# A change to a kernel

A Trainium2 kernel in Tile for eight cores. Each change is traced through the code before it is run; then its result is given, and at the end why.

## The inputs

From the reference program:

~~~python
kernel_name = 'mk_flamingo_gated_d2_seqx_r8_3512eb'
~~~

The reference program's inputs, by name, type and shape, before any split over the cores:

~~~text
x: bfloat16 [16, 128, 128]
ctx_1024: bfloat16 [16, 128, 128]
g_xattn: bfloat16 [2]
g_ffn: bfloat16 [2]
L0_xattn_w_q: bfloat16 [128, 128]
L0_xattn_b_q: bfloat16 [128]
L0_xattn_w_k: bfloat16 [128, 128]
L0_xattn_b_k: bfloat16 [128]
L0_xattn_w_v: bfloat16 [128, 128]
L0_xattn_b_v: bfloat16 [128]
L0_xattn_w_o: bfloat16 [128, 128]
L0_xattn_b_o: bfloat16 [128]
L0_ffn_gate_w: bfloat16 [128, 64]
L0_ffn_shared_gate_w: bfloat16 [128, 1]
L0_ffn_shared_gate_up_w: bfloat16 [128, 512]
L0_ffn_shared_down_w: bfloat16 [256, 128]
L0_ffn_expert_gate_up_w: bfloat16 [64, 128, 128]
L0_ffn_expert_down_w: bfloat16 [64, 64, 128]
L1_xattn_Wq: bfloat16 [128, 128]
L1_xattn_bq: bfloat16 [128]
L1_xattn_Wk: bfloat16 [128, 128]
L1_xattn_bk: bfloat16 [128]
L1_xattn_Wv: bfloat16 [128, 128]
L1_xattn_bv: bfloat16 [128]
L1_xattn_Wo: bfloat16 [128, 128]
L1_xattn_bo: bfloat16 [128]
L1_ffn_W: bfloat16 [128, 128]
L1_ffn_b: bfloat16 [128]
L1_ffn_V_r: bfloat16 [128, 32]
L1_ffn_C: bfloat16 [128, 32]
~~~

## The kernel

This version passes the check below.

~~~python
import numpy as np
import ml_dtypes
import concourse.bass as bass
import concourse.tile as tile
from concourse import mybir
BF = mybir.dt.bfloat16
F32 = mybir.dt.float32
U32 = mybir.dt.uint32
AF = mybir.ActivationFunctionType
ALU = mybir.AluOpType
AX = mybir.AxisListType
EPS = 1e-5
CS = float(1.0 / np.sqrt(8.0))
B3 = ("core_a", "core_b", "hbm")
def input_shard_spec():
    return {"x": (B3, None, None), "ctx_1024": (B3, None, None)}
def _consts():
    ident = np.eye(128, dtype=np.float32)
    upper = np.triu(np.ones((128, 128), np.float32))
    ones = np.ones((128, 128), np.float32)
    head = (np.arange(128)[:, None] // 16 == np.arange(8)[None, :]).astype(np.float32)
    return np.concatenate([ident, upper, ones, head], axis=1)
def kernel(tc, ins, outs):
    nc = tc.nc
    out = outs[0]
    mm = nc.tensor.matmul
    pools = []
    def pool(cm):
        pools.append(cm)
        return cm.__enter__()
    const = pool(tc.sbuf_pool(name="const", bufs=1))
    work = pool(tc.sbuf_pool(name="work", bufs=2))
    psum = pool(tc.psum_pool(name="psum", bufs=2))
    def ps(shape, dt, tag, name):
        return psum.tile(shape, dt, tag=tag, bufs={"s": 2, "t": 2, "m": 4}[tag], name=name)
    cf = _consts()
    consts_d = nc.inline_tensor(cf.astype(ml_dtypes.bfloat16), name="k_consts")
    rank_np = -(np.arange(8)[None, :] < np.arange(8)[:, None]).astype(np.float32)
    rank_d = nc.inline_tensor(rank_np, name="k_rank")
    def load(eng, name, shape, src):
        t = const.tile(shape, BF, name=name)
        eng.dma_start(out=t[:], in_=src)
        return t
    x = load(nc.sync, "x", [128, 2, 128], ins["x"].rearrange("b s d -> s b d"))
    cst = load(nc.scalar, "cst", [128, cf.shape[1]], consts_d[:])
    ctxt = load(nc.sync, "ctxt", [128, 2, 128], ins["ctx_1024"].rearrange("b s d -> s b d"))
    ident = cst[:, 0:128]
    upper_ones = cst[:, 128:384]
    headm = cst[:, 384:392]
    names = [dict(zip("qkvo", ("w_q", "w_k", "w_v", "w_o"))), dict(zip("qkvo", ("Wq", "Wk", "Wv", "Wo")))]
    bnames = [dict(zip("qkvo", ("b_q", "b_k", "b_v", "b_o"))), dict(zip("qkvo", ("bq", "bk", "bv", "bo")))]
    W = {}
    rows = {}
    brow = const.tile([1, 4, 128], BF, name="brow")
    def loadw(eng, n, l):
        W[n, l] = load(eng, f"w{n}{l}", [128, 128], ins[f"L{l}_xattn_{names[l][n]}"][:, :])
    def loadb(eng, n, l):
        src = ins[f"L{l}_xattn_{bnames[l][n]}"][:]
        if n in "qk":
            k = "qk".index(n) + 2 * l
            eng.dma_start(out=brow[:, k, :], in_=src.unsqueeze(0))
            rows[n, l] = brow[:, k, :]
        else:
            rows[n, l] = load(eng, f"b{n}{l}", [128, 128], src.partition_broadcast(128))
    loadw(nc.scalar, "k", 0)
    loadb(nc.sync, "k", 0)
    loadw(nc.sync, "q", 0)
    loadb(nc.sync, "q", 0)
    gt = const.tile([128, 4], BF, name="gt")
    nc.sync.dma_start(out=gt[:, 0:2], in_=ins["g_xattn"][:].partition_broadcast(128))
    loadw(nc.sync, "v", 0)
    loadb(nc.sync, "v", 0)
    nc.sync.dma_start(out=gt[:, 2:4], in_=ins["g_ffn"][:].partition_broadcast(128))
    loadw(nc.sync, "o", 0)
    loadb(nc.sync, "o", 0)
    wg = const.tile([128, 65], BF, name="wg")
    nc.sync.dma_start(out=wg[:, 0:64], in_=ins["L0_ffn_gate_w"][:, :])
    nc.sync.dma_start(out=wg[:, 64:65], in_=ins["L0_ffn_shared_gate_w"][:, :])
    wgu = const.tile([128, 2, 64, 64], BF, name="wgu")
    def load_gu(c):
        for k2 in range(2):
            nc.sync.dma_start(
                out=wgu[:, k2, 16 * c : 16 * c + 16, :],
                in_=ins["L0_ffn_expert_gate_up_w"][16 * c : 16 * c + 16, :, 64 * k2 : 64 * k2 + 64].rearrange(
                    "e h f -> h e f"
                ),
            )
    for n in "kq":
        loadw(nc.sync, n, 1)
        loadb(nc.sync, n, 1)
    wsgu = load(nc.sync, "wsgu", [128, 512], ins["L0_ffn_shared_gate_up_w"][:, :])
    load_gu(0)
    load_gu(1)
    wsd = load(nc.sync, "wsd", [128, 2, 128], ins["L0_ffn_shared_down_w"].rearrange("(c p) h -> p c h", p=128))
    pid = nc.sync.partition_id()
    rmask = const.tile([64, 8], F32, name="rmask")
    nc.sync.dma_start(out=rmask[:], in_=rank_d[bass.ds(pid, 1), :].flatten().partition_broadcast(64))
    load_gu(2)
    for n in "vo":
        loadw(nc.sync, n, 1)
        loadb(nc.sync, n, 1)
    load_gu(3)
    wd = const.tile([128, 16, 2, 128], BF, name="wd")
    wdv = ins["L0_ffn_expert_down_w"].rearrange("(q e) (i r) h -> (e i) q (r h)", e=4, r=2)
    for c in range(2):
        nc.sync.dma_start(
            out=wd[:, 8 * c : 8 * c + 8].rearrange("p q r h -> p q (r h)"), in_=wdv[:, 8 * c : 8 * c + 8, :]
        )
    wf = load(nc.sync, "wf", [128, 128], ins["L1_ffn_W"][:, :])
    vr = load(nc.sync, "vr", [128, 32], ins["L1_ffn_V_r"][:, :])
    cr = load(nc.sync, "cr", [128, 32], ins["L1_ffn_C"][:, :])
    bf = load(nc.sync, "bf", [128, 128], ins["L1_ffn_b"][:].partition_broadcast(128))
    def ct(shape, dt, name):
        return const.tile(shape, dt, name=name)
    mhalf = ct([128, 2], F32, "mhalf")
    wpad = [ct([128, 2, 2, 8, 16], BF, f"wpad{l}") for l in range(2)]
    bpad = [ct([128, 2, 2, 8, 16], BF, f"bpad{l}") for l in range(2)]
    mpad = ct([128, 2, 2, 8, 16], BF, "mpad")
    v1 = [ct([128, 2, 16, 9], BF, f"v1_{l}") for l in range(2)]
    onesb = ct([128, 256], BF, "onesb")
    headm32 = ct([128, 8], F32, "headm32")
    identf = ct([128, 128], F32, "identf")
    wgf = ct([128, 65], F32, "wgf")
    tg = ct([128, 4], F32, "tg")
    tgbo = [ct([128, 128], F32, f"tgbo{l}") for l in range(2)]
    tgbf = ct([128, 128], F32, "tgbf")
    xp = ct([128, 2, 128], F32, "xp")
    x1 = ct([128, 2, 128], F32, "x1")
    x2 = ct([128, 2, 128], F32, "x2")
    x2p = ct([128, 2, 128], F32, "x2p")
    x3 = ct([128, 2, 128], F32, "x3")
    ctxT = ct([128, 256], BF, "ctxT")
    qT = [ct([128, 2, 2, 128], BF, f"qT{l}") for l in range(2)]
    kTm = [ct([128, 8, 2, 256], BF, f"kTm{l}") for l in range(2)]
    kTp = [ct([128, 2, 256], BF, f"kTp{l}") for l in range(2)]
    vec, act, pl_ = nc.vector, nc.scalar, nc.gpsimd
    wz = ct([128, 512], BF, "wz")
    def zero(t):
        vec.memset(t[:].rearrange("p b g i d -> p (b g i d)").bitcast(U32), 0)
    def warm(n):
        for _ in range(n):
            pd = ps([128, 512], F32, "t", "pd")
            mm(pd[:], wz[:, 0:128], wz[:], start=True, stop=True)
    def stats(xt, mv, ve, name):
        st = work.tile([128, 6], F32, tag="st", bufs=4, name=f"st_{name}")
        vec.bn_stats(st[:], xt)
        vec.bn_aggr(mv, st[:])
        if ve is not None:
            vec.tensor_scalar(ve, mv[:, 1:2], EPS, None, ALU.add)
    def stat_tiles(name):
        return ct([128, 2, 2], F32, f"mv_{name}"), ct([128, 2], F32, f"ve_{name}"), ct([128, 2], F32, f"rs_{name}")
    def power(rs, ve, n):
        pl_.tensor_tensor(rs, ve, mhalf[:, 0:n], ALU.pow)
    def normed(xt, mv, rs, dt, name):
        xn = work.tile([128, 128], dt, tag=f"xn{'b' if dt == BF else 'f'}", bufs=4, name=f"xn_{name}")
        vec.tensor_scalar(xn[:], xt, mv[:, 0:1], rs, ALU.subtract, ALU.mult)
        return xn
    def tr(dst, src, tag="m", eng=None):
        pt = ps([src.shape[-1], 128], BF, tag, "pt")
        nc.tensor.transpose(pt[:], src, ident)
        if eng is vec:
            vec.tensor_copy(dst, pt[:])
        else:
            act.copy(dst, pt[:])
    def pad_row(l, n, eng):
        f = eng.copy if eng is act else eng.tensor_copy
        a = "qk".index(n)
        f(bpad[l][0:1, a, :, :, 0:8], rows[n, l].rearrange("p (g i d) -> p g i d", g=2, i=8))
    def pad_w(n):
        vec.tensor_copy(
            wpad[0][:, "qk".index(n), :, :, 0:8], W[n, 0][:].rearrange("p (g i d) -> p g i d", g=2, i=8)
        )
    def k_proj(l, g):
        pk = ps([128, 256], F32, "m", "pk")
        mm(pk[:], wpad[l][:, 1, g].rearrange("p i d -> p (i d)"), ctxT[:], start=True, stop=False)
        mm(pk[:], bpad[l][:, 1, g].rearrange("p i d -> p (i d)"), onesb[:], start=False, stop=True)
        return pk
    def v_proj(l, b):
        pv = ps([128, 16, 8], F32, "m", "pv")
        mm(pv[:], ctxT[:, 128 * b : 128 * b + 128], W["v", l][:], start=True, stop=True)
        vec.tensor_tensor(
            v1[l][:, b, :, 0:8], pv[:], rows["v", l][:].rearrange("p (h d) -> p h d", d=8), ALU.add
        )
    def q_proj(l, b, xn):
        xnT = work.tile([128, 128], BF, tag="xnT", bufs=2, name="xnT")
        tr(xnT[:], xn[:])
        for g in range(2):
            pq = ps([128, 128], F32, "m", "pq")
            mm(pq[:], wpad[l][:, 0, g].rearrange("p i d -> p (i d)"), xnT[:], start=True, stop=False)
            mm(pq[:], bpad[l][:, 0, g].rearrange("p i d -> p (i d)"), onesb[:, 0:128], start=False, stop=True)
            act.mul(qT[l][:, b, g, :], pq[:], CS)
    units = [(0, 0), (0, 1), (1, 0), (1, 1)]
    class Attn:
        def __init__(self, l, xres, xo):
            self.l, self.xres, self.xo = l, xres, xo
            self.po, self.qm, self.pT, self.sm, self.st = {}, {}, {}, {}, {}
        def S(self, k):
            b, g = units[k // 2]
            hh = k % 2
            sm = ps([128, 4, 128], F32, "s", "sm")
            mm(
                sm[:],
                qT[self.l][:, b, g, :],
                kTm[self.l][:, 4 * hh : 4 * hh + 4, g, 128 * b : 128 * b + 128],
                start=True,
                stop=True,
            )
            self.sm[k] = sm
        def X(self, k):
            b, g = units[k // 2]
            hh = k % 2
            vec.tensor_reduce(mpad[:, b, g, 4 * hh : 4 * hh + 4, 8:9], self.sm[k][:], AX.X, ALU.max, negate=True)
        def M(self, u):
            b, g = units[u]
            pq = ps([128, 128], F32, "m", "pqm")
            mm(pq[:], ident, qT[self.l][:, b, g, :], start=True, stop=False)
            mm(pq[:], mpad[:, b, g].rearrange("p i d -> p (i d)"), ident, start=False, stop=True)
            self.pq = pq
        def Q(self, u):
            self.qm[u] = work.tile([128, 128], BF, tag="qm", bufs=3, name="qm")
            act.copy(self.qm[u][:], self.pq[:])
        def T(self, k):
            b, g = units[k // 2]
            st = ps([128, 4, 128], F32, "t", "st")
            for i in range(4):
                mm(
                    st[:, i, :],
                    kTm[self.l][:, 4 * (k % 2) + i, g, 128 * b : 128 * b + 128],
                    self.qm[k // 2][:],
                    start=True,
                    stop=True,
                )
            self.st[k] = st
        def E(self, k):
            self.pT[k] = work.tile([128, 4, 128], BF, tag="pT", bufs=3, name="pT")
            act.activation(self.pT[k][:], self.st[k][:], AF.Exp)
        def A(self, k):
            b, g = units[k // 2]
            if b not in self.po:
                self.po[b] = ps([128, 16, 9], F32, "m", f"po{b}")
            for i in range(4):
                h = 8 * g + 4 * (k % 2) + i
                mm(self.po[b][:, h, :], self.pT[k][:, i, :], v1[self.l][:, b, h, :], start=True, stop=True)
        def F(self, b):
            po = self.po[b]
            rc = work.tile([128, 16, 1], F32, tag="rc", name="rc")
            vec.reciprocal(rc[:], po[:, :, 8:9])
            self.on = work.tile([128, 16, 8], BF, tag="on", name="on")
            vec.tensor_tensor(self.on[:], po[:, :, 0:8], rc[:].to_broadcast([128, 16, 8]), ALU.mult)
        def G(self, b):
            oT = work.tile([128, 128], BF, tag="oT", name="oT")
            tr(oT[:], self.on[:].rearrange("p h d -> p (h d)"))
            self.pw = ps([128, 128], F32, "m", "pw")
            mm(self.pw[:], oT[:], W["o", self.l][:], start=True, stop=True)
        def R(self, b):
            l = self.l
            vec.scalar_tensor_tensor(self.xo[b], self.pw[:], tg[:, l : l + 1], self.xres[b], ALU.mult, ALU.add)
        def run(self, steps, extra=None):
            for step in steps.split():
                if step[0].islower():
                    extra[step]()
                else:
                    getattr(self, step[0])(int(step[1]))
    PIPE = (
        "S2 X2 M0 Q0 S3 X3 S4 X4 T0 E0 T1 M1 Q1 E1 S5 X5 S6 X6 A0 T2 E2 M2 Q2 S7 X7 A1 T3 E3 A2 T4 E4 M3 Q3 A3 F0 "
        "T5 E5 A4 T6 E6 G0 A5 T7 R0 E7"
    )
    E = mybir.EngineType
    order = tc.manual_schedule(engines={E.PE, E.DVE, E.Activation, E.Pool})
    order.__enter__()
    pl_.memset(mhalf[:], -0.5)
    pl_.memset(onesb[:], 1.0)
    pl_.memset(v1[0][:], 1.0)
    vec.memset(wz[:].bitcast(U32), 0)
    zero(wpad[0])
    zero(bpad[0])
    vec.memset(bpad[0][0:1, 1, :, :, 8:9], 1.0)
    zero(mpad)
    vec.tensor_copy(headm32[:], headm)
    warm(6)
    for b in range(2):
        tr(ctxT[:, 128 * b : 128 * b + 128], ctxt[:, b, :])
    mva, vea, rsa = stat_tiles("a0")
    stats(x[:, 0, :], mva[:, 0], None, "a00")
    stats(x[:, 1, :], mva[:, 1], None, "a01")
    vec.tensor_scalar(vea[:], mva[:, :, 1], EPS, None, ALU.add)
    power(rsa[:], vea[:], 2)
    pad_w("k")
    pad_row(0, "k", act)
    warm(1)
    pk = [k_proj(0, g) for g in range(2)]
    pad_row(0, "q", act)
    for g in range(2):
        act.copy(kTp[0][:, g, :], pk[g][:])
    pad_w("q")
    xn = {0: normed(x[:, 0, :], mva[:, 0], rsa[:, 0:1], BF, "a00")}
    warm(2)
    def mask0(i, g, eng=None):
        if eng is act:
            act.mul(kTm[0][:, i, g, :], kTp[0][:, g, :], headm32[:, i : i + 1])
        else:
            vec.tensor_scalar(kTm[0][:, i, g, :], kTp[0][:, g, :], headm32[:, i : i + 1], None, ALU.mult)
    for i in range(4):
        mask0(i, 0)
    q_proj(0, 0, xn[0])
    at0 = Attn(0, [xp[:, b, :] for b in range(2)], [x1[:, b, :] for b in range(2)])
    at0.run("S0")
    for i in range(4, 8):
        mask0(i, 0)
    at0.run("S1 X0")
    xn[1] = normed(x[:, 1, :], mva[:, 1], rsa[:, 1:2], BF, "a01")
    for i in range(4):
        mask0(i, 1, act)
    at0.run("X1")
    warm(1)
    for i in range(4, 8):
        mask0(i, 1)
    at0.run(PIPE.split(" S4")[0])
    q_proj(0, 1, xn[1])
    act.activation(tg[:], gt[:], AF.Tanh)
    for b in range(2):
        v_proj(0, b)
    pl_.tensor_scalar(tgbo[0][:], rows["o", 0][:], tg[:, 0:1], None, ALU.mult)
    pl_.tensor_tensor(xp[:], x[:], tgbo[0][:].unsqueeze(1).to_broadcast([128, 2, 128]), ALU.add)
    pl_.tensor_copy(identf[:], ident)
    pl_.tensor_copy(wgf[:], wg[:])
    pl_.memset(wpad[1][:], 0.0)
    pl_.memset(bpad[1][:], 0.0)
    pl_.memset(bpad[1][0:1, 1, :, :, 8:9], 1.0)
    pl_.memset(v1[1][:], 1.0)
    pl_.memset(kTm[1][:, 0:4], 0.0)
    pl_.memset(kTm[1][:, 4:8], 0.0)
    pad_row(1, "k", pl_)
    pad_row(1, "q", pl_)
    at0.run("S4" + PIPE.split(" S4")[1])
    cnts = ct([64, 8, 1], F32, "cnts")
    of = ct([128, 2, 128], BF, "of")
    every = ct([128, 2, 8, 128], BF, "every")
    hiT = ct([128, 256], BF, "hiT")
    xfT = ct([128, 256], F32, "xfT")
    mask = ct([128, 2, 64], BF, "mask")
    WT = ct([64, 256], BF, "WT")
    t8 = ct([128, 2, 8], F32, "t8")
    nm = ct([128, 2], F32, "nm")
    ex = ct([128, 2, 64], F32, "ex")
    mvf, vef, rsf = stat_tiles("f")
    xf = {}
    pf = {}
    pl = ps([128, 2, 65], F32, "m", "pl")
    def r_stat(b):
        stats(x1[:, b, :], mvf[:, b], vef[:, b : b + 1], f"f{b}")
        power(rsf[:, b : b + 1], vef[:, b : b + 1], 1)
    def r_norm(b):
        xf[b] = normed(x1[:, b, :], mvf[:, b], rsf[:, b : b + 1], F32, f"f{b}")
        pf[b] = ps([128, 128], F32, "s", "pxf")
        nc.tensor.transpose(pf[b][:], xf[b][:], identf[:])
        act.copy(xfT[:, 128 * b : 128 * b + 128], pf[b][:])
    def r_logit(b):
        mm(pl[:, b, :], xfT[:, 128 * b : 128 * b + 128], wgf[:], start=True, stop=True)
    def r_hi(b):
        vec.tensor_copy(hiT[:, 128 * b : 128 * b + 128], xfT[:, 128 * b : 128 * b + 128])
    def r_top(b):
        vec.max(t8[:, b, :], pl[:, b, 0:64])
        rep = work.tile([128, 64], F32, tag="rep", name="rep")
        vec.match_replace(rep[:], t8[:, b, :], pl[:, b, 0:64], -3.0e38)
        vec.tensor_tensor(mask[:, b, :], rep[:], pl[:, b, 0:64], ALU.not_equal)
        vec.tensor_scalar(nm[:, b : b + 1], t8[:, b, 0:1], -1.0, None, ALU.mult)
        act.activation(ex[:, b, :], pl[:, b, 0:64], AF.Exp, bias=nm[:, b : b + 1])
    def w1T(n):
        pt = ps([128, 128], BF, "t", "ptw")
        nc.tensor.transpose(pt[:], W[n, 1][:], ident)
        if n in "kq":
            act.copy(wpad[1][:, "qk".index(n), :, :, 0:8], pt[:].rearrange("p (g i d) -> p g i d", g=2, i=8))
        else:
            t = ct([128, 128], BF, f"wT{n}")
            act.copy(t[:], pt[:])
            W[n, 1] = t
    def mask1(i):
        nc.sync.dma_start(out=kTm[1][16 * i : 16 * i + 16, i], in_=kTp[1][16 * i : 16 * i + 16])
    w1T("k")
    w1T("q")
    r_stat(0)
    at0.run("A6 A7 F1")
    r_norm(0)
    at0.G(1)
    r_logit(0)
    at0.R(1)
    r_stat(1)
    for g in range(2):
        pk = k_proj(1, g)
        act.copy(kTp[1][:, g, :], pk[:])
    for i in range(8):
        mask1(i)
    r_hi(0)
    r_top(0)
    warm(3)
    r_norm(1)
    r_logit(1)
    r_hi(1)
    r_top(1)
    thz = ct([128, 2, 1], F32, "thz")
    act.activation(thz[:], pl[:, :, 64:65], AF.Tanh, scale=0.5)
    dumm = ct([128, 2], F32, "dumm")
    act.activation(dumm[:, 0:1], thz[:, 0, :], AF.Silu)
    pl_.tensor_scalar(tgbo[1][:], rows["o", 1][:], tg[:, 1:2], None, ALU.mult)
    pp = ps([64, 256], F32, "m", "pp")
    mm(pp[:], mask[:, 0, :], upper_ones, start=True, stop=False)
    mm(pp[:, 128:256], mask[:, 1, :], upper_ones[:, 0:128], start=False, stop=True)
    mycnt = ct([64, 1], F32, "mycnt")
    posT = ct([64, 256], F32, "posT")
    em = ct([128, 2, 64], F32, "em")
    sm8 = ct([128, 2], F32, "sm8")
    rc8 = ct([128, 2], F32, "rc8")
    sg0 = ct([128, 2], F32, "sg0")
    sg = ct([128, 2], F32, "sg")
    pre = ct([64, 8], F32, "pre")
    thr0 = ct([64, 1], F32, "thr0")
    thr = ct([64, 1], F32, "thr")
    WL = ct([64, 256], BF, "WL")
    wbc = ct([128, 16, 256], BF, "wbc")
    wl_d = nc.dram_tensor("wl_scratch", [64, 256], BF)
    vec.tensor_copy(mycnt[:], pp[:, 255:256])
    with tc.collective(replica_groups=[list(range(8))], shared_outs=[cnts[:]], sems=1) as cc:
        (recv,) = cc.sems
        n = cc.remote_dma_broadcast_einops(cnts[:], mycnt[:], remote_sem=recv, repeat="R p f -> S p R f")
        cc.wait_inc(recv, n, acquire=[cnts[:]])
    hb = ct([128, 16, 2, 256], BF, "hb")
    hw = ct([128, 16, 2, 256], BF, "hw")
    gv = wgu[:].rearrange("p a (q e) (f r) -> p a q r (e f)", e=4, r=2)
    py = [ps([128, 128], F32, "m", f"py{b}") for b in range(2)]
    ash = ct([128, 2, 256], BF, "ash")
    xsh = ct([128, 2, 128], F32, "xsh")
    gu = {}
    def mm_gate(q):
        pg = ps([128, 2, 256], F32, "s", "pg")
        pu = ps([128, 2, 256], F32, "t", "pu")
        for r in range(2):
            w = wsgu[:, 128 * r : 128 * r + 128] if q < 0 else gv[:, 0, q, r]
            mm(pg[:, r, :], w, hiT[:], start=True, stop=True)
        for r in range(2):
            w = wsgu[:, 256 + 128 * r : 384 + 128 * r] if q < 0 else gv[:, 1, q, r]
            mm(pu[:, r, :], w, hiT[:], start=True, stop=True)
        gu[q] = [pg, pu]
    def silu(q):
        sl_ = work.tile([128, 2, 256], BF, tag="sil", bufs=3, name="sil")
        act.activation(sl_[:], gu[q][0][:], AF.Silu)
        if q % 2 == 1 and 0 < q < 14:
            us = work.tile([128, 2, 256], BF, tag="us", bufs=3, name="us")
            act.copy(us[:], gu[q][1][:])
            gu[q][1] = us
        gu[q][0] = sl_
    def prod(q):
        vec.tensor_tensor(ash[:] if q < 0 else hb[:, q], gu[q][0][:], gu[q][1][:], ALU.mult)
    def scale(q):
        e = pl_ if q % 3 == 1 else vec
        e.tensor_tensor(hw[:, q], hb[:, q], wbc[:, q, :].unsqueeze(1).to_broadcast([128, 2, 256]), ALU.mult)
    def down(q):
        for r in range(2):
            for b in range(2):
                mm(
                    py[b][:],
                    hw[:, q, r, 128 * b : 128 * b + 128],
                    wd[:, q, r, :],
                    start=(q == 0 and r == 0),
                    stop=(q == 10 and r == 1),
                )
    for b in range(2):
        vec.scalar_tensor_tensor(
            em[:, b], ex[:, b], 1.0, mask[:, b, :], ALU.mult, ALU.mult, accum_out=sm8[:, b : b + 1]
        )
    vec.reciprocal(rc8[:], sm8[:])
    for b in range(2):
        wtok = work.tile([128, 64], BF, tag="wtok", name="wtok")
        vec.tensor_scalar(wtok[:], em[:, b], rc8[:, b : b + 1], None, ALU.mult)
        tr(WT[:, 128 * b : 128 * b + 128], wtok[:], "m", vec)
    mm_gate(-1)
    mm_gate(0)
    silu(-1)
    silu(0)
    mm_gate(1)
    vec.tensor_copy(posT[:], pp[:])
    vec.tensor_scalar(sg0[:], thz[:, :, 0], 0.5, 0.5, ALU.mult, ALU.add)
    vec.tensor_scalar(sg[:], sg0[:], tg[:, 2:3], None, ALU.mult)
    prod(-1)
    vec.scalar_tensor_tensor(
        pre[:], cnts[:].rearrange("p r f -> p (r f)"), 1.0, rmask[:], ALU.mult, ALU.mult, accum_out=thr0[:]
    )
    vec.tensor_scalar(thr[:], thr0[:], 64.0, None, ALU.add)
    vec.scalar_tensor_tensor(WL[:], posT[:], thr[:, 0:1], WT[:], ALU.is_le, ALU.mult)
    nc.sync.dma_start(out=wl_d[:, :], in_=WL[:])
    for c in range(2):
        for e4 in range(4):
            src = wl_d[:, :].rearrange("(q e) t -> e q t", e=4)[e4][8 * c : 8 * c + 8]
            (nc.sync if e4 % 2 == 0 else nc.gpsimd).dma_start(
                out=wbc[32 * e4 : 32 * e4 + 32, 8 * c : 8 * c + 8, :], in_=src.partition_broadcast(32)
            )
    prod(0)
    psh = []
    def shared_down(b):
        psh.append(ps([128, 128], F32, "m", "psh"))
        for c in range(2):
            mm(psh[b][:], ash[:, c, 128 * b : 128 * b + 128], wsd[:, c, :], start=(c == 0), stop=(c == 1))
        vec.scalar_tensor_tensor(xsh[:, b, :], psh[b][:], sg[:, b : b + 1], x1[:, b, :], ALU.mult, ALU.add)
    vrT = ct([32, 128], BF, "vrT")
    crT = ct([32, 128], BF, "crT")
    weff = ct([128, 128], BF, "weff")
    def ffn_w():
        tr(vrT[:], vr[:])
        tr(crT[:], cr[:])
        pwf = ps([128, 128], F32, "m", "pwf")
        mm(pwf[:], wf[:], ident, start=True, stop=False)
        mm(pwf[:], vrT[:], crT[:], start=False, stop=True)
        act.copy(weff[:], pwf[:])
        pl_.tensor_scalar(tgbf[:], bf[:], tg[:, 3:4], None, ALU.mult)
    late = {10: [0], 11: [2, 1], 12: [3], 13: [4, 5], 14: [6], 15: [7, 8]}
    for q in range(1, 16):
        silu(q)
        if q < 15:
            mm_gate(q + 1)
        prod(q)
        if q == 1:
            shared_down(0)
            shared_down(1)
        if q == 4:
            w1T("v")
            w1T("o")
        if q in (5, 6):
            v_proj(1, q - 5)
        if q == 12:
            ffn_w()
        if q in late:
            for d in late[q]:
                scale(d)
            for d in late[q]:
                if d % 3 != 1:
                    down(d)
            if q in (12, 14):
                down({12: 1, 14: 4}[q])
    act.activation(dumm[:, 1:2], gu[15][0][:, 0, 0:1], AF.Exp)
    for q in (13, 9, 11, 12, 14, 15, 10):
        scale(q)
        if q % 3 != 1:
            down(q)
        if q == 11:
            down(7)
    down(13)
    down(10)
    for b in range(2):
        vec.scalar_tensor_tensor(x2[:, b, :], py[b][:], tg[:, 2:3], xsh[:, b, :], ALU.mult, ALU.add)
    mvb, veb, rsb = stat_tiles("a1")
    for b in range(2):
        stats(x2[:, b, :], mvb[:, b], None, f"a1{b}")
    vec.tensor_scalar(veb[:], mvb[:, :, 1], EPS, None, ALU.add)
    power(rsb[:], veb[:], 2)
    pl_.tensor_tensor(x2p[:], x2[:], tgbo[1][:].unsqueeze(1).to_broadcast([128, 2, 128]), ALU.add)
    xn = [normed(x2[:, b, :], mvb[:, b], rsb[:, b : b + 1], BF, f"a1{b}") for b in range(2)]
    q_proj(1, 0, xn[0])
    at1 = Attn(1, [x2p[:, b, :] for b in range(2)], [x3[:, b, :] for b in range(2)])
    at1.run("S0 S1 X0 X1")
    at1.run(PIPE.split(" M0")[0])
    q_proj(1, 1, xn[1])
    at1.run("M0" + PIPE.split(" M0")[1])
    mvg, veg, rsg = stat_tiles("g")
    x3p = {}
    with tc.collective(replica_groups=[list(range(8))], shared_outs=[every[:]], sems=2) as cc:
        def f_stat(b):
            stats(x3[:, b, :], mvg[:, b], veg[:, b : b + 1], f"g{b}")
            power(rsg[:, b : b + 1], veg[:, b : b + 1], 1)
            x3p[b] = work.tile([128, 128], F32, tag="x3p", name="x3p")
            pl_.tensor_tensor(x3p[b][:], x3[:, b, :], tgbf[:], ALU.add)
        def f_out(b):
            xn = normed(x3[:, b, :], mvg[:, b], rsg[:, b : b + 1], BF, f"g{b}")
            xnT = work.tile([128, 128], BF, tag="xnT", bufs=2, name="xnT")
            tr(xnT[:], xn[:])
            pf_ = ps([128, 128], F32, "m", "pf")
            mm(pf_[:], xnT[:], weff[:], start=True, stop=True)
            return pf_
        def f_send(b, pf_):
            vec.scalar_tensor_tensor(of[:, b, :], pf_[:], tg[:, 3:4], x3p[b][:], ALU.mult, ALU.add)
            n = cc.remote_dma_broadcast_einops(
                every[:, b], of[:, b, :], remote_sem=cc.sems[b], repeat="R p f -> S p R f"
            )
            cc.wait_inc(cc.sems[b], n, acquire=[every[:, b]])
            nc.sync.dma_start(out=out.rearrange("(r b) s d -> b s r d", r=8)[b], in_=every[:, b])
        f_stat(0)
        at1.run("A6 A7 F1")
        p0 = f_out(0)
        at1.run("G1")
        f_send(0, p0)
        at1.run("R1")
        f_stat(1)
        p1 = f_out(1)
        f_send(1, p1)
    order.__exit__(None, None, None)
    for cm in reversed(pools):
        cm.__exit__(None, None, None)
~~~

## The check

Each version is built for the chip and then run in the instruction-level simulator with its race detector on. The run must end, and the outputs must be finite and agree with the reference within bounds. A version can fail by a data race, a semaphore race, a deadlock, NaN or inf, wrong values, a read of memory that it has not written, or a refusal by the build. The simulator fills memory that was never written with NaN and refuses most reads of bytes that still belong to an earlier tile. Tile gives a tile its slot at its first write; tiles of one tag take their slots in the order in which the code first writes them, while other ready work may be reordered; a deadlock over slots is found when the kernel is built.

## Change 1, to the kernel above

~~~diff
--- before.py
+++ after.py
@@ -32,7 +32,7 @@
     work = pool(tc.sbuf_pool(name="work", bufs=2))
     psum = pool(tc.psum_pool(name="psum", bufs=2))
     def ps(shape, dt, tag, name):
-        return psum.tile(shape, dt, tag=tag, bufs={"s": 2, "t": 2, "m": 4}[tag], name=name)
+        return psum.tile(shape, dt, tag=tag, bufs={"s": 2, "t": 3, "m": 3}[tag], name=name)
     cf = _consts()
     consts_d = nc.inline_tensor(cf.astype(ml_dtypes.bfloat16), name="k_consts")
     rank_np = -(np.arange(8)[None, :] < np.arange(8)[:, None]).astype(np.float32)
@@ -193,7 +193,7 @@
     class Attn:
         def __init__(self, l, xres, xo):
             self.l, self.xres, self.xo = l, xres, xo
-            self.po, self.qm, self.pT, self.sm, self.st = {}, {}, {}, {}, {}
+            self.qm, self.pT, self.sm, self.st, self.oT, self.on = {}, {}, {}, {}, {}, {}
         def S(self, k):
             b, g = units[k // 2]
             hh = k % 2
@@ -236,22 +236,24 @@
             act.activation(self.pT[k][:], self.st[k][:], AF.Exp)
         def A(self, k):
             b, g = units[k // 2]
-            if b not in self.po:
-                self.po[b] = ps([128, 16, 9], F32, "m", f"po{b}")
+            if k == 0:
+                self.po = ps([128, 2, 16, 9], F32, "m", "po")
             for i in range(4):
                 h = 8 * g + 4 * (k % 2) + i
-                mm(self.po[b][:, h, :], self.pT[k][:, i, :], v1[self.l][:, b, h, :], start=True, stop=True)
+                mm(self.po[:, b, h, :], self.pT[k][:, i, :], v1[self.l][:, b, h, :], start=True, stop=True)
         def F(self, b):
-            po = self.po[b]
             rc = work.tile([128, 16, 1], F32, tag="rc", name="rc")
-            vec.reciprocal(rc[:], po[:, :, 8:9])
-            self.on = work.tile([128, 16, 8], BF, tag="on", name="on")
-            vec.tensor_tensor(self.on[:], po[:, :, 0:8], rc[:].to_broadcast([128, 16, 8]), ALU.mult)
+            vec.reciprocal(rc[:], self.po[:, b, :, 8:9])
+            self.on[b] = work.tile([128, 16, 8], BF, tag="on", name="on")
+            vec.tensor_tensor(
+                self.on[b][:], self.po[:, b, :, 0:8], rc[:].to_broadcast([128, 16, 8]), ALU.mult
+            )
         def G(self, b):
-            oT = work.tile([128, 128], BF, tag="oT", name="oT")
-            tr(oT[:], self.on[:].rearrange("p h d -> p (h d)"))
+            self.oT[b] = work.tile([128, 128], BF, tag="oT", name="oT")
+            tr(self.oT[b][:], self.on[b][:].rearrange("p h d -> p (h d)"))
+        def P(self, b):
             self.pw = ps([128, 128], F32, "m", "pw")
-            mm(self.pw[:], oT[:], W["o", self.l][:], start=True, stop=True)
+            mm(self.pw[:], self.oT[b][:], W["o", self.l][:], start=True, stop=True)
         def R(self, b):
             l = self.l
             vec.scalar_tensor_tensor(self.xo[b], self.pw[:], tg[:, l : l + 1], self.xres[b], ALU.mult, ALU.add)
@@ -263,7 +265,7 @@
                     getattr(self, step[0])(int(step[1]))
     PIPE = (
         "S2 X2 M0 Q0 S3 X3 S4 X4 T0 E0 T1 M1 Q1 E1 S5 X5 S6 X6 A0 T2 E2 M2 Q2 S7 X7 A1 T3 E3 A2 T4 E4 M3 Q3 A3 F0 "
-        "T5 E5 A4 T6 E6 G0 A5 T7 R0 E7"
+        "T5 E5 A4 T6 E6 A5 T7 E7 G0 A6 A7 P0 F1"
     )
     E = mybir.EngineType
     order = tc.manual_schedule(engines={E.PE, E.DVE, E.Activation, E.Pool})
@@ -293,8 +295,7 @@
     for g in range(2):
         act.copy(kTp[0][:, g, :], pk[g][:])
     pad_w("q")
-    xn = {0: normed(x[:, 0, :], mva[:, 0], rsa[:, 0:1], BF, "a00")}
-    warm(2)
+    xn = [normed(x[:, b, :], mva[:, b], rsa[:, b : b + 1], BF, f"a0{b}") for b in range(2)]
     def mask0(i, g, eng=None):
         if eng is act:
             act.mul(kTm[0][:, i, g, :], kTp[0][:, g, :], headm32[:, i : i + 1])
@@ -303,20 +304,22 @@
     for i in range(4):
         mask0(i, 0)
     q_proj(0, 0, xn[0])
+    q_proj(0, 1, xn[1])
     at0 = Attn(0, [xp[:, b, :] for b in range(2)], [x1[:, b, :] for b in range(2)])
     at0.run("S0")
     for i in range(4, 8):
         mask0(i, 0)
     at0.run("S1 X0")
-    xn[1] = normed(x[:, 1, :], mva[:, 1], rsa[:, 1:2], BF, "a01")
-    for i in range(4):
-        mask0(i, 1, act)
+    warm(2)
+    mask0(0, 1, act)
+    mask0(1, 1, act)
+    mask0(2, 1)
+    mask0(3, 1)
     at0.run("X1")
     warm(1)
     for i in range(4, 8):
         mask0(i, 1)
     at0.run(PIPE.split(" S4")[0])
-    q_proj(0, 1, xn[1])
     act.activation(tg[:], gt[:], AF.Tanh)
     for b in range(2):
         v_proj(0, b)
@@ -366,8 +369,55 @@
         vec.tensor_tensor(mask[:, b, :], rep[:], pl[:, b, 0:64], ALU.not_equal)
         vec.tensor_scalar(nm[:, b : b + 1], t8[:, b, 0:1], -1.0, None, ALU.mult)
         act.activation(ex[:, b, :], pl[:, b, 0:64], AF.Exp, bias=nm[:, b : b + 1])
+    hb = ct([128, 16, 2, 256], BF, "hb")
+    hw = ct([128, 16, 2, 256], BF, "hw")
+    gv = wgu[:].rearrange("p a (q e) (f r) -> p a q r (e f)", e=4, r=2)
+    ash = ct([128, 2, 256], BF, "ash")
+    xsh = ct([128, 2, 128], F32, "xsh")
+    gu = {}
+    EVAC = (1, 3, 5, 7, 9, 11, 13)
+    POOL_PROD = (1, 3, 5, 7)
+    POOL_SCALE = (0, 2, 4, 6, 8)
+    DVE_AT = {8: [1], 9: [3], 10: [5], 11: [7], 12: [9], 13: [10], 14: [11, 12], 15: [13, 14, 15]}
+    POOL_AT = {8: [0], 9: [2], 10: [4], 11: [6], 12: [8]}
+    DOWN_AT = {9: [1], 10: [3, 0], 11: [5], 12: [7, 2], 13: [9], 14: [10, 4], 15: [11, 12], 16: [6, 13, 14, 8, 15]}
+    DOWN = [d for q in sorted(DOWN_AT) for d in DOWN_AT[q]]
+    def mm_gate(q):
+        pg = ps([128, 2, 256], F32, "s", "pg")
+        pu = ps([128, 2, 256], F32, "t", "pu")
+        for r in range(2):
+            w = wsgu[:, 128 * r : 128 * r + 128] if q < 0 else gv[:, 0, q, r]
+            mm(pg[:, r, :], w, hiT[:], start=True, stop=True)
+        for r in range(2):
+            w = wsgu[:, 256 + 128 * r : 384 + 128 * r] if q < 0 else gv[:, 1, q, r]
+            mm(pu[:, r, :], w, hiT[:], start=True, stop=True)
+        gu[q] = [pg, pu]
+    def silu(q):
+        sl_ = work.tile([128, 2, 256], BF, tag="sil", bufs=5, name="sil")
+        act.activation(sl_[:], gu[q][0][:], AF.Silu)
+        if q in EVAC:
+            us = work.tile([128, 2, 256], BF, tag="us", bufs=4, name="us")
+            act.copy(us[:], gu[q][1][:])
+            gu[q][1] = us
+        gu[q][0] = sl_
+    def prod(q):
+        e = pl_ if q in POOL_PROD else vec
+        e.tensor_tensor(ash[:] if q < 0 else hb[:, q], gu[q][0][:], gu[q][1][:], ALU.mult)
+    def scale(q):
+        e = pl_ if q in POOL_SCALE else vec
+        e.tensor_tensor(hw[:, q], hb[:, q], wbc[:, q, :].unsqueeze(1).to_broadcast([128, 2, 256]), ALU.mult)
+    def down(q):
+        for r in range(2):
+            for b in range(2):
+                mm(
+                    py[:, b, :],
+                    hw[:, q, r, 128 * b : 128 * b + 128],
+                    wd[:, q, r, :],
+                    start=(q == DOWN[0] and r == 0 and b == 0),
+                    stop=(q == DOWN[-1] and r == 1 and b == 1),
+                )
     def w1T(n):
-        pt = ps([128, 128], BF, "t", "ptw")
+        pt = ps([128, 128], BF, "m", "ptw")
         nc.tensor.transpose(pt[:], W[n, 1][:], ident)
         if n in "kq":
             act.copy(wpad[1][:, "qk".index(n), :, :, 0:8], pt[:].rearrange("p (g i d) -> p g i d", g=2, i=8))
@@ -377,26 +427,32 @@
             W[n, 1] = t
     def mask1(i):
         nc.sync.dma_start(out=kTm[1][16 * i : 16 * i + 16, i], in_=kTp[1][16 * i : 16 * i + 16])
+    at0.run("R0")
+    r_stat(0)
+    at0.G(1)
     w1T("k")
     w1T("q")
-    r_stat(0)
-    at0.run("A6 A7 F1")
-    r_norm(0)
-    at0.G(1)
-    r_logit(0)
+    warm(1)
+    at0.P(1)
     at0.R(1)
     r_stat(1)
+    r_norm(0)
     for g in range(2):
         pk = k_proj(1, g)
         act.copy(kTp[1][:, g, :], pk[:])
     for i in range(8):
         mask1(i)
+    r_logit(0)
+    warm(3)
     r_hi(0)
+    r_norm(1)
+    w1T("v")
+    w1T("o")
     r_top(0)
-    warm(3)
-    r_norm(1)
+    warm(1)
     r_logit(1)
     r_hi(1)
+    mm_gate(-1)
     r_top(1)
     thz = ct([128, 2, 1], F32, "thz")
     act.activation(thz[:], pl[:, :, 64:65], AF.Tanh, scale=0.5)
@@ -424,46 +480,8 @@
         (recv,) = cc.sems
         n = cc.remote_dma_broadcast_einops(cnts[:], mycnt[:], remote_sem=recv, repeat="R p f -> S p R f")
         cc.wait_inc(recv, n, acquire=[cnts[:]])
-    hb = ct([128, 16, 2, 256], BF, "hb")
-    hw = ct([128, 16, 2, 256], BF, "hw")
-    gv = wgu[:].rearrange("p a (q e) (f r) -> p a q r (e f)", e=4, r=2)
-    py = [ps([128, 128], F32, "m", f"py{b}") for b in range(2)]
-    ash = ct([128, 2, 256], BF, "ash")
-    xsh = ct([128, 2, 128], F32, "xsh")
-    gu = {}
-    def mm_gate(q):
-        pg = ps([128, 2, 256], F32, "s", "pg")
-        pu = ps([128, 2, 256], F32, "t", "pu")
-        for r in range(2):
-            w = wsgu[:, 128 * r : 128 * r + 128] if q < 0 else gv[:, 0, q, r]
-            mm(pg[:, r, :], w, hiT[:], start=True, stop=True)
-        for r in range(2):
-            w = wsgu[:, 256 + 128 * r : 384 + 128 * r] if q < 0 else gv[:, 1, q, r]
-            mm(pu[:, r, :], w, hiT[:], start=True, stop=True)
-        gu[q] = [pg, pu]
-    def silu(q):
-        sl_ = work.tile([128, 2, 256], BF, tag="sil", bufs=3, name="sil")
-        act.activation(sl_[:], gu[q][0][:], AF.Silu)
-        if q % 2 == 1 and 0 < q < 14:
-            us = work.tile([128, 2, 256], BF, tag="us", bufs=3, name="us")
-            act.copy(us[:], gu[q][1][:])
-            gu[q][1] = us
-        gu[q][0] = sl_
-    def prod(q):
-        vec.tensor_tensor(ash[:] if q < 0 else hb[:, q], gu[q][0][:], gu[q][1][:], ALU.mult)
-    def scale(q):
-        e = pl_ if q % 3 == 1 else vec
-        e.tensor_tensor(hw[:, q], hb[:, q], wbc[:, q, :].unsqueeze(1).to_broadcast([128, 2, 256]), ALU.mult)
-    def down(q):
-        for r in range(2):
-            for b in range(2):
-                mm(
-                    py[b][:],
-                    hw[:, q, r, 128 * b : 128 * b + 128],
-                    wd[:, q, r, :],
-                    start=(q == 0 and r == 0),
-                    stop=(q == 10 and r == 1),
-                )
+    mm_gate(0)
+    vec.tensor_copy(posT[:], pp[:])
     for b in range(2):
         vec.scalar_tensor_tensor(
             em[:, b], ex[:, b], 1.0, mask[:, b, :], ALU.mult, ALU.mult, accum_out=sm8[:, b : b + 1]
@@ -472,16 +490,9 @@
     for b in range(2):
         wtok = work.tile([128, 64], BF, tag="wtok", name="wtok")
         vec.tensor_scalar(wtok[:], em[:, b], rc8[:, b : b + 1], None, ALU.mult)
-        tr(WT[:, 128 * b : 128 * b + 128], wtok[:], "m", vec)
-    mm_gate(-1)
-    mm_gate(0)
-    silu(-1)
-    silu(0)
-    mm_gate(1)
-    vec.tensor_copy(posT[:], pp[:])
+        tr(WT[:, 128 * b : 128 * b + 128], wtok[:])
     vec.tensor_scalar(sg0[:], thz[:, :, 0], 0.5, 0.5, ALU.mult, ALU.add)
     vec.tensor_scalar(sg[:], sg0[:], tg[:, 2:3], None, ALU.mult)
-    prod(-1)
     vec.scalar_tensor_tensor(
         pre[:], cnts[:].rearrange("p r f -> p (r f)"), 1.0, rmask[:], ALU.mult, ALU.mult, accum_out=thr0[:]
     )
@@ -491,9 +502,13 @@
     for c in range(2):
         for e4 in range(4):
             src = wl_d[:, :].rearrange("(q e) t -> e q t", e=4)[e4][8 * c : 8 * c + 8]
-            (nc.sync if e4 % 2 == 0 else nc.gpsimd).dma_start(
+            nc.sync.dma_start(
                 out=wbc[32 * e4 : 32 * e4 + 32, 8 * c : 8 * c + 8, :], in_=src.partition_broadcast(32)
             )
+    silu(-1)
+    silu(0)
+    mm_gate(1)
+    prod(-1)
     prod(0)
     psh = []
     def shared_down(b):
@@ -512,41 +527,29 @@
         mm(pwf[:], vrT[:], crT[:], start=False, stop=True)
         act.copy(weff[:], pwf[:])
         pl_.tensor_scalar(tgbf[:], bf[:], tg[:, 3:4], None, ALU.mult)
-    late = {10: [0], 11: [2, 1], 12: [3], 13: [4, 5], 14: [6], 15: [7, 8]}
+    py = None
     for q in range(1, 16):
         silu(q)
         if q < 15:
             mm_gate(q + 1)
         prod(q)
-        if q == 1:
-            shared_down(0)
-            shared_down(1)
-        if q == 4:
-            w1T("v")
-            w1T("o")
+        for d in DVE_AT.get(q, ()):
+            scale(d)
+        for d in POOL_AT.get(q, ()):
+            scale(d)
+        if q in (3, 4):
+            shared_down(q - 3)
         if q in (5, 6):
             v_proj(1, q - 5)
-        if q == 12:
-            ffn_w()
-        if q in late:
-            for d in late[q]:
-                scale(d)
-            for d in late[q]:
-                if d % 3 != 1:
-                    down(d)
-            if q in (12, 14):
-                down({12: 1, 14: 4}[q])
+        if q == 9:
+            py = ps([128, 2, 128], F32, "m", "py")
+        for d in DOWN_AT.get(q, ()):
+            down(d)
     act.activation(dumm[:, 1:2], gu[15][0][:, 0, 0:1], AF.Exp)
-    for q in (13, 9, 11, 12, 14, 15, 10):
-        scale(q)
-        if q % 3 != 1:
-            down(q)
-        if q == 11:
-            down(7)
-    down(13)
-    down(10)
+    for d in DOWN_AT[16]:
+        down(d)
     for b in range(2):
-        vec.scalar_tensor_tensor(x2[:, b, :], py[b][:], tg[:, 2:3], xsh[:, b, :], ALU.mult, ALU.add)
+        vec.scalar_tensor_tensor(x2[:, b, :], py[:, b, :], tg[:, 2:3], xsh[:, b, :], ALU.mult, ALU.add)
     mvb, veb, rsb = stat_tiles("a1")
     for b in range(2):
         stats(x2[:, b, :], mvb[:, b], None, f"a1{b}")
@@ -554,12 +557,13 @@
     power(rsb[:], veb[:], 2)
     pl_.tensor_tensor(x2p[:], x2[:], tgbo[1][:].unsqueeze(1).to_broadcast([128, 2, 128]), ALU.add)
     xn = [normed(x2[:, b, :], mvb[:, b], rsb[:, b : b + 1], BF, f"a1{b}") for b in range(2)]
+    warm(4)
     q_proj(1, 0, xn[0])
+    q_proj(1, 1, xn[1])
     at1 = Attn(1, [x2p[:, b, :] for b in range(2)], [x3[:, b, :] for b in range(2)])
     at1.run("S0 S1 X0 X1")
-    at1.run(PIPE.split(" M0")[0])
-    q_proj(1, 1, xn[1])
-    at1.run("M0" + PIPE.split(" M0")[1])
+    at1.run(PIPE.split(" T0")[0])
+    at1.run("T0" + PIPE.split(" T0")[1])
     mvg, veg, rsg = stat_tiles("g")
     x3p = {}
     with tc.collective(replica_groups=[list(range(8))], shared_outs=[every[:]], sems=2) as cc:
@@ -582,14 +586,15 @@
             )
             cc.wait_inc(cc.sems[b], n, acquire=[every[:, b]])
             nc.sync.dma_start(out=out.rearrange("(r b) s d -> b s r d", r=8)[b], in_=every[:, b])
+        at1.run("R0")
         f_stat(0)
-        at1.run("A6 A7 F1")
+        at1.G(1)
+        ffn_w()
+        at1.run("P1 R1")
+        f_stat(1)
         p0 = f_out(0)
-        at1.run("G1")
+        p1 = f_out(1)
         f_send(0, p0)
-        at1.run("R1")
-        f_stat(1)
-        p1 = f_out(1)
         f_send(1, p1)
     order.__exit__(None, None, None)
     for cm in reversed(pools):
~~~

### Trace

1. Hunks in order.
   - `ps`: PSUM tags go from s2/t2/m4 to s2/t3/m3, still 8 banks.
   - `Attn`: `po` becomes one `[128, 2, 16, 9]` tile for both batches. `on` and `oT` become dicts, and `P` is split out of `G`.
   - `PIPE`: the tail now holds A6, A7, P0 and F1 and drops R0.
   - Start of layer 0: both `normed` calls and both `q_proj` calls come first. The `mask0` split between engines changes and the `warm` calls move.
   - Expert helpers move up. `EVAC`, `POOL_PROD`, `POOL_SCALE`, `DVE_AT`, `POOL_AT` and `DOWN_AT` are new. `sil` gets 5 buffers and `us` gets 4. `py` is one tile. `w1T` uses tag m.
   - Router: R0, G1, P1 and R1 are reordered, `w1T("v")` and `w1T("o")` move here, and `mm_gate(-1)` and `mm_gate(0)` come earlier.
   - `WT` is now copied by the Scalar engine, and the `wbc` DMAs are all on sync.
   - Expert loop: driven by the tables. `ffn_w()` leaves the loop.
   - Layer 1: both `q_proj` calls come first.
   - Tail: R0, `f_stat(0)`, G1, `ffn_w()`, P1 R1, `f_stat(1)`, two `f_out`, two `f_send`.

2. Sizes in banks. `po` is 288 fp32 = 1152 bytes and `py` is 256 fp32 = 1024 bytes. Each fits one 2 KiB bank. SBUF grows by two `sil` and one `us` of 1024 bytes each. The large residents (`wgu`, `hb` and `hw` at 16 KiB each, `kTm` 16 KiB, `wd` and `wbc` 8 KiB each) leave a wide margin, so no closer sum is needed.

3. Can F0 read `po` on Vector while A4 writes the other half of that bank? PIPE has "A3 F0 T5 E5 A4". Both touch the one tile `self.po`, and Tile orders same-bank accesses of two engines within a tensor. A4 therefore waits for F0, which is earlier in Vector's list and needs only A0 to A3. There is neither a conflict nor a cycle. Each A matmul has `start=True`, which clears bits only; the Trainium skill's PSUM page says the data stays, so the finished heads survive.

4. Do three m slots suffice in layer 0? After A0, `po` holds one slot. M2 and M3 take `pqm`, freed by Q2 and Q3. G0 takes `pt`, freed by the Scalar copy. P0 takes `pw`, freed by R0, which comes after F1 on Vector. G1 and `w1T` then use freed slots. `pl` takes its slot at `r_logit(0)` and keeps it through the `thz` activation; beside it, the two `ptw` tiles of v and o fill the other two and are freed by Scalar copies. `pp` follows. No first write waits for something later in its own chain.

5. Tags s and t. `pg(-1)` takes the slot of `pxf(0)` and `pg(0)` that of `pxf(1)`, both read by earlier Scalar copies. `pg(1)` needs `silu(-1)`, listed before `mm_gate(1)`. `pu(2)` needs the slot of `pu(-1)`, freed by `prod(-1)`, listed before the loop. At q=7, `mm_gate(8)` needs `pu(5)`, freed by the Scalar `us` copy at q=5. At q=14, `pu(15)` needs `pu(12)`, read by `prod(12)`. These close.

6. Are the Pool products legal? `POOL_PROD` is 1, 3, 5, 7, and every one is in `EVAC`, so `gu[q][1]` is the SBUF tile `us`. Pool touches no PSUM there. `us(9)` is the fifth tile and reuses `us(1)`, freed by Pool's `prod(1)`. `sil(4)` reuses `sil(-1)` and `sil(6)` reuses `sil(1)`; both readers come earlier. Pool's scales start at q=8, after all four products in program order.

7. Scales and downs. `DVE_AT` gives 1, 3, 5, 7, 9 to 15; `POOL_AT` gives 0, 2, 4, 6, 8: all sixteen once. `DOWN` reads 1, 3, 0, 5, 7, 2, 9, 10, 4, 11, 12, 6, 13, 14, 8, 15, again sixteen once. First trip, q=9: `down(1)` follows `scale(1)` of q=8. Middle trip, q=12: `down(7)` and `down(2)` follow `scale(7)` of q=11 and `scale(2)` of q=9. Last trip: `down(15)` follows `scale(15)` of q=15.

8. Accumulation in `py`. `start` is true only for d=1, r=0, b=0, and clears the bits of the whole bank. The next matmul, b=1 with `start=False`, finds clear bits and overwrites; later ones add. This is the idiom of one `first_mm` with disjoint columns that the Trainium skill's PSUM page gives. It closes.

9. Router. `mm_gate(-1)` follows `r_hi(1)`, so both halves of `hiT` exist. `posT` is copied after `pp` finishes. `WT` is written by Scalar copies listed before `silu(-1)`, and `WL` reads it. `W["v", 1]` and `W["o", 1]` are replaced by their transposes before `v_proj(1, …)` and layer 1's P.

10. The moved `ffn_w()` takes with it everything that it writes in SBUF: `vrT`, `crT`, `weff` and, in its last line, `pl_.tensor_scalar(tgbf[:], bf[:], tg[:, 3:4], None, ALU.mult)`. Who reads these before the new call? `weff` is read in `f_out`, and `f_out(0)` now follows `ffn_w()`, so it is written in time.

11. `tgbf` is the other result. Its declaration `tgbf = ct([128, 128], F32, "tgbf")` writes nothing, and the only write in the kernel is the line quoted in step 10. Its reader is in `f_stat`: `pl_.tensor_tensor(x3p[b][:], x3[:, b, :], tgbf[:], ALU.add)`. The new tail runs `at1.run("R0")`, `f_stat(0)`, `at1.G(1)`, `ffn_w()`. So `f_stat(0)` issues the read of `tgbf` before the code has written it once.

12. Could the schedule swap them? Both instructions are on Pool, which is in the `manual_schedule` set, so the code's order is kept. Tile's tracking would in any case see a read first and a write second, giving a write-after-read edge that holds the write back. Nothing earlier writes `tgbf`: the old call at q == 12 was deleted. The tile has not even received its slot at that read, since a slot comes at the first write. `f_stat(1)` comes after `ffn_w()` and would be right; only batch 0 is hit.

13. Remaining tail. `p0` and `p1` hold two m slots with `xnT` transposes in the third; both `pf` tiles are read in `f_send`, after both `f_out` calls. `pw` of R1 is free by then. No further fault appears.

14. Weighing. The slot and bank changes trace clean. The read of `tgbf` in `f_stat(0)` before its only write is certain on every schedule. It should be met as a read of never-written memory, at the build or at that instruction; if the bytes were handed out as NaN instead, NaN in the output would be the second reading. The forecast is a failure by an unwritten read.

Verdict before the run: it reads memory that it has not written, or goes out of bounds (chance of passing: 3 in 100).

### Result

The version read memory that it had not written, or went out of bounds.

~~~text
concourse.bass_interp.WorkerFailure: Worker process crashed during simulation: 1 (exit code 1), 2 (exit code 1), 3 (exit code 1), 4 (exit code 1), 5 (exit code 1), 6 (exit code 1), 7 (exit code 1), 8 (exit code 1)
Worker 1 raised RuntimeError: Attempt to read data for sbuf tensor tgbf_187 (id: 48) accessed memory that's uninitialized
(The other workers' errors are in this exception's `raised`, and on stderr.)
~~~

## Trying a fix

Steps 11 and 12 found it: the message's sbuf tensor tgbf_187 (id: 48) on worker 1 is the `tgbf` that `f_stat(0)` reads before `ffn_w()`. A repair must write it earlier on Pool; moving only that write leaves the moved PSUM work alone.

~~~diff
--- before.py
+++ after.py
@@ -527,5 +527,4 @@
         mm(pwf[:], vrT[:], crT[:], start=False, stop=True)
         act.copy(weff[:], pwf[:])
-        pl_.tensor_scalar(tgbf[:], bf[:], tg[:, 3:4], None, ALU.mult)
     py = None
     for q in range(1, 16):
@@ -557,4 +556,5 @@
     power(rsb[:], veb[:], 2)
     pl_.tensor_tensor(x2p[:], x2[:], tgbo[1][:].unsqueeze(1).to_broadcast([128, 2, 128]), ALU.add)
+    pl_.tensor_scalar(tgbf[:], bf[:], tg[:, 3:4], None, ALU.mult)
     xn = [normed(x2[:, b, :], mvb[:, b], rsb[:, b : b + 1], BF, f"a1{b}") for b in range(2)]
     warm(4)
~~~

Pool now writes `tgbf` after `x2p` and before both `f_stat` reads; its inputs `bf` and `tg` have earlier writers. `weff` is still written by `ffn_w()` before `f_out(0)`. No PSUM tile, slot order or buffer size changes, and the build already passed. What remains is a fault in the tail or a race that the crash hid; the trace of slots and sends shows none, so passing is likely. Chance of passing: 90 in 100.

The patched version passed the check.

The pass confirms that the read of `tgbf` was the only fault the check finds; the patched version was not run on a chip. The patch cures the fault: Pool's order now puts the write ahead of both reads. It gives up only that the `tgbf` line moves late with `ffn_w()`. Calling `ffn_w()` before `f_stat(0)` would also order them, untested. The write need not be on Pool, as the text before the patch has it: if the code placed it on Vector ahead of `f_stat(0)`, Tile would make Pool's read wait for it, also untested.

## Why change 1 failed

The deciding rule, that a read must follow the first write of its bytes, comes from the check's text. Before the change the call of `ffn_w()` at q == 12 stood ahead of both `f_stat` calls, and Pool's fixed order kept it there. A chip would be harmed (not run): the code adds whatever bytes lie there into `x3p[0]`, and `f_send(0, p0)` sends that result to the output.

The trace in hindsight. The forecast was right, by the right cause. Steps 11 and 12 decided it and hold: one write of `tgbf`, placed after `f_stat(0)`, and no escape through reordering.

Step 14 left open whether the read is met "at the build or at that instruction", or as NaN. The result settles it: the build let it through and the simulator refused the read. The patched version keeps the slot and bank changes and passed, which supports steps 3 to 9 for the build and the simulator only.

To carry over. When a helper call that writes several tiles is moved later, list every tile it writes and check each one's first reader separately; here `weff` was still in time and `tgbf` was not.
